# A change to a kernel

A Trainium2 kernel in Tile. Each change is traced through the code before it is run; then its result is given, and at the end why.

## The inputs

From the reference program:

~~~python
kernel_name = 'mk_gps_d2_gnn_r16_9b443a'
~~~

The reference program's inputs, by name, type and shape:

~~~text
x: float32 [625, 1024]
src: int32 [10000]
dst: int32 [10000]
L0_gnn_rms_w: float32 [1024]
L0_gnn_W_down: float32 [1024, 256]
L0_gnn_Wl: float32 [256, 256]
L0_gnn_Wr: float32 [256, 256]
L0_gnn_att: float32 [4, 64]
L0_gnn_W_up: float32 [256, 1024]
L0_mix_W_q: float32 [1024, 1024]
L0_mix_b_q: float32 [1024]
L0_mix_W_k: float32 [1024, 1024]
L0_mix_b_k: float32 [1024]
L0_mix_W_v: float32 [1024, 1024]
L0_mix_b_v: float32 [1024]
L0_mix_W_o: float32 [1024, 1024]
L0_mix_b_o: float32 [1024]
L0_ffn_w_gate: float32 [256, 1024]
L0_ffn_w_up: float32 [256, 1024]
L0_ffn_w_down: float32 [1024, 256]
L1_gnn_W_self0: float32 [1024, 1024]
L1_gnn_W_neigh0: float32 [1024, 1024]
L1_gnn_b0: float32 [1024]
L1_gnn_W_self1: float32 [1024, 1024]
L1_gnn_W_neigh1: float32 [1024, 1024]
L1_gnn_b1: float32 [1024]
L1_mix_Wq: float32 [1024, 1024]
L1_mix_bq: float32 [1024]
L1_mix_Wk: float32 [1024, 1024]
L1_mix_bk: float32 [1024]
L1_mix_Wv: float32 [1024, 1024]
L1_mix_bv: float32 [1024]
L1_mix_Wo: float32 [1024, 1024]
L1_mix_bo: float32 [1024]
L1_ffn_g1: float32 [1024]
L1_ffn_g2: float32 [1024]
L1_ffn_Wq: float32 [1024, 1024]
L1_ffn_Wkc: float32 [256, 1024]
L1_ffn_Wvc: float32 [256, 1024]
L1_ffn_Wo: float32 [1024, 1024]
L1_ffn_Wr: float32 [8, 1024]
L1_ffn_expert_bias: float32 [8]
L1_ffn_sW1: float32 [1024, 1024]
L1_ffn_sW2: float32 [1024, 1024]
L1_ffn_sW3: float32 [1024, 1024]
L1_ffn_eW1: float32 [8, 1024, 1024]
L1_ffn_eW2: float32 [8, 1024, 1024]
L1_ffn_eW3: float32 [8, 1024, 1024]
~~~

## The kernel

This version passes the check below. Parts that the changes do not touch are left out, as marked.

~~~python
from contextlib import ExitStack
import concourse.bass as bass
import concourse.tile as tile
from concourse import mybir
from concourse.masks import make_identity
from concourse._compat import with_exitstack
# ... lines 7 to 12 stand in the diff
AX = mybir.AxisListType
PSUM = bass.MemoryType.PSUM
DRAM = bass.MemoryType.DRAM
N = 625
NT = 5
P = 125
NP = 626
HN = 313
E = 10000
ET = E // P
EN = -(-E // 128)
EF = E // 128
ER = E - EF * 128
D = 1024
KC = D // 128
# ... lines 28 to 40 left out
def attempt(ctx: ExitStack, tc: tile.TileContext, w: dict, out: bass.AP, shifted: bool):
    nc = tc.nc
    const = ctx.enter_context(tc.tile_pool(name="const", bufs=1))
    dram = ctx.enter_context(tc.tile_pool(name="dram", bufs=1, space=DRAM))
    psums = []
    def ps1(name):
        pool, n = psums[-1]
        return pool.tile([128, 512], FP, tag="ps1", name=name, bufs=n)
    def ps2(name):
        return psums[-1][0].tile([128, 2, 512], FP, tag="ps2", name=name, bufs=3)
    ident = const.tile([128, 128], FP, name="ident")
    make_identity(nc, ident)
# ... lines 53 to 56 left out
    ones = const.tile([128, 128], FP, name="ones")
    nc.vector.memset(ones, 1.0)
# ... lines 59 to 62 left out
    inside = const.tile([128, 2], FP, name="inside")
    nc.vector.memset(inside, 1.0)
    def test(col, src, n, pool):
        p, f = src.shape
        lo = pool.tile([128, n], FP, tag="lo", name="lo", bufs=1)[0:p, 0:f]
        hi = pool.tile([128, n], FP, tag="hi", name="hi", bufs=1)[0:p, 0:f]
        nc.vector.tensor_scalar(lo, src, LEAST, None, op0=ALU.is_ge)
        nc.vector.tensor_scalar(hi, src, MOST, None, op0=ALU.is_le)
        nc.vector.tensor_tensor(lo, lo, hi, op=ALU.mult)
        nc.vector.tensor_reduce(inside[0:p, col:col + 1], lo, AX.X, ALU.min)
    turn = [0]
    def copy(dst, src):
        turn[0] ^= 1
        if turn[0]:
            nc.vector.tensor_copy(dst, src)
        else:
            nc.scalar.activation(dst, src, AF.Copy)
    def rows(pool, src, lo, n, tag, bufs=2):
        t = pool.tile([128, n], FP, tag=tag, name=tag, bufs=bufs)
        nc.sync.dma_start(out=t, in_=src[:, lo:lo + n].to_broadcast([128, n]))
        return t
    class Half:
        def __init__(self, pool, src, c, tag="w", padded=None):
            v = src.rearrange("(k p) n -> p k n", p=128)
            self.parts = []
            for i in range(2):
                t = pool.tile([128, 4, 512], FP, tag=tag, name="w", padded_shape=padded)
                nc.sync.dma_start(out=t, in_=v[:, 4 * i:4 * i + 4, c * 512:(c + 1) * 512])
                self.parts.append(t)
        def __call__(self, k, lo=0, n=512):
            return self.parts[k // 4][:, k % 4, lo:lo + n]
    def group(dst, pairs):
        for i, (lhsT, rhs) in enumerate(pairs):
            nc.tensor.matmul(dst, lhsT=lhsT, rhs=rhs, start=(i == 0), stop=(i == len(pairs) - 1))
    def feat(name, pairs):
        p = ps2(name)
        for h in range(2):
            group(p[:, h, :HN], [(a, b[:, h * HN:(h + 1) * HN]) for a, b in pairs])
        return p[:, :, :HN]
    def halves(ap):
        return ap.rearrange("p (h n) -> p h n", h=2)
    def nodes(t):
        return slice(t * P, (t + 1) * P)
    def pad(T):
        nc.vector.memset(T[:, :, N:NP], 0.0)
    def transpose_in(T, t, src, finish=None):
        for h in range(2):
            p = ps1("ptr").rearrange("p (c n) -> p c n", c=4)
            for c in range(4):
                k = 4 * h + c
                nc.tensor.transpose(p[:, c, :P], src[:, k * 128:(k + 1) * 128], ident[:P, :P])
            dst = T[:, 4 * h:4 * h + 4, nodes(t)]
            if finish is None:
                copy(dst, p[:, :, :P])
            else:
                finish(dst, p[:, :, :P], h)
    def rows_dma(eng, dst, src):
        eng.dma_start(out=dst[0:112], in_=src[0:112])
# ... lines 121 to 127 stand in the diff
            self.open = []
        def __call__(self, prep=None, pe=None, after=None, after2=None):
            if prep is not None:
                prep()
            for steps in self.open:
                if steps:
                    steps.pop(0)()
            self.open = [steps for steps in self.open if steps]
            if pe is not None:
                pe()
            self.open.append([f for f in (after, after2) if f is not None])
# ... lines 139 to 142 left out
    wpool = graph.enter_context(tc.tile_pool(name="w", bufs=6))
    big = graph.enter_context(tc.tile_pool(name="big", bufs=2))
    midp = graph.enter_context(tc.tile_pool(name="mid", bufs=4))
    mixed_up = graph.enter_context(ExitStack())
    mix = mixed_up.enter_context(tc.tile_pool(name="mix", bufs=1))
    hand = graph.enter_context(ExitStack())
    hand.enter_context(tc.manual_schedule(engines={
# ... lines 150 to 152 left out
    hold = {}
    def mid(shape, name):
        return midp.tile(shape, FP, tag="mid", name=name)
    def bigT(name):
        return big.tile([128, KC, NP], FP, tag="big", name=name, padded_shape=[128, KC, 640])
    class LinearAttention:
        def __init__(self, xnT, names, bq, work, rows_on):
            self.xnT, self.names, self.work, self.rows_on = xnT, names, work, rows_on
            self.bq = mix.tile([128, KC], FP, tag="bq", name="bq", bufs=2)
            rows_on.dma_start(out=self.bq, in_=bq)
            self.kv = []
        def bias(self, src, c, tag):
            t = mix.tile([128, 512], FP, tag=tag, name=tag, bufs=1)
            self.rows_on.dma_start(out=t, in_=src[:, c * 512:(c + 1) * 512].to_broadcast([128, 512]))
            return t
        def half(self, c):
            Wk, bk, Wv, bv = (w[n] for n in self.names[1:])
            self.wk, self.wv = Half(wpool, Wk, c), Half(wpool, Wv, c)
            self.bk, self.bv = self.bias(bk, c, "bk_t"), self.bias(bv, c, "bv_t")
            self.kf = mid([P, NT, 512], "kf")
            self.v = mid([P, NT, 4, 129], "v")
            nc.gpsimd.memset(self.v[:, :, :, 128:129], 1.0)
            self.kv.append(mix.tile([128, 4, 256], FP, tag="kv", name="kv", bufs=2))
        def key(self, t):
            kf, bk, wk = self.kf, self.bk, self.wk
            def pe():
                hold["pk", t] = ps1("pk")
                group(hold["pk", t][:P], [(self.xnT[:, k, nodes(t)], wk(k)) for k in range(KC)])
            def after():
                kb = mix.tile([P, 512], FP, tag="kb", name="kb", bufs=1)
                nc.vector.tensor_tensor(kb, hold.pop(("pk", t))[:P], bk[:P], op=ALU.add)
                ke = mix.tile([P, 512], FP, tag="ke", name="ke", bufs=1)
                nc.scalar.activation(ke, kb, AF.Exp)
                nc.scalar.activation(kb, kb, AF.Relu)
                hold["k", t] = ke, kb
            def after2():
                ke, kb = hold.pop(("k", t))
                nc.vector.scalar_tensor_tensor(kf[:, t, :], ke, 1.0, kb, op0=ALU.min, op1=ALU.add)
            do(None, pe, after, after2)
            self.work(6.9)
        def value(self, t):
            v, bv, wv = self.v, self.bv, self.wv
            def pe():
                hold["pv", t] = ps1("pv")
                group(hold["pv", t][:P], [(self.xnT[:, k, nodes(t)], wv(k)) for k in range(KC)])
            def after():
                nc.vector.tensor_tensor(v[:, t, :, 0:128],
                                        hold.pop(("pv", t))[:P].rearrange("p (a b) -> p a b", a=4),
                                        bv[:P].rearrange("p (a b) -> p a b", a=4), op=ALU.add)
            do(None, pe, after)
            self.work(6.9)
        def states(self):
            kf, v, kv = self.kf, self.v, self.kv[-1]
            def state(a):
                def pe():
                    hold["pkv", a] = ps1("pkv")
                    group(hold["pkv", a][:, :129], [(kf[:, t, a * 128:(a + 1) * 128], v[:, t, a, :])
                                                    for t in range(NT)])
                def after():
                    pkv = hold.pop(("pkv", a))
                    nc.vector.tensor_tensor(kv[:, a, 0:128], pkv[:, 0:128], blockmask, op=ALU.mult)
                    ks = mix.tile([128, 1], FP, tag="ks", name="ks", bufs=2)
                    nc.vector.tensor_copy(ks, pkv[:, 128:129])
                    nc.vector.tensor_scalar(kv[:, a, 128:256], blockmask, ks, None, op0=ALU.mult)
# ... lines 217 to 219 left out
        def query(self, m):
            if m % 4 == 0:
                self.wq = Half(wpool, w[self.names[0]], m // 4)
            wq = self.wq
            def pe():
                hold["pq"] = feat("pq", [(wq(k, m % 4 * 128, 128), self.xnT[:, k, :]) for k in range(KC)])
            def after():
                pq = hold["pq"]
                qe = mix.tile([128, NP], FP, tag="qe", name="qe", bufs=1)
                nc.scalar.activation(halves(qe), pq, AF.Exp, bias=self.bq[:, m:m + 1])
                qf = mix.tile([128, NP], FP, tag="qf", name="qf", bufs=2)
                nc.scalar.activation(halves(qf), pq, AF.Relu, bias=self.bq[:, m:m + 1])
                nc.vector.scalar_tensor_tensor(qf, qe, 1.0, qf, op0=ALU.min, op1=ALU.add)
                hold["qf", m] = qf
            do(None, pe, after)
            self.work(8.5)
        def answer(self, m, oT):
            kv, a = self.kv[m // 4], m % 4
            def pe():
                hold["pdo"] = [feat("pd", [(kv[:, a, 128:256], hold["qf", m])]),
                               feat("po", [(kv[:, a, 0:128], hold["qf", m])])]
            def after():
                pd, po = hold["pdo"]
                z = mix.tile([128, NP], FP, tag="qe", name="z", bufs=1)
                nc.vector.tensor_scalar(halves(z), pd, 1e-6, None, op0=ALU.add)
                nc.vector.reciprocal(z, z)
                nc.vector.tensor_tensor(halves(oT[:, m, :]), po, halves(z), op=ALU.mult)
            do(None, pe, after)
            self.work(3.5)
    with ExitStack() as st0:
        main = st0.enter_context(tc.tile_pool(name="l0", bufs=1))
        goT = main.tile([128, 2, N], FP, name="goT")
        xl1 = main.tile([P, NT, 4, 65], FP, name="xl1")
        table = dram.tile([128 * 3080, 4], FP, name="table")
        tview = table[0:N * N, :].rearrange("(u p d) h -> p u (d h)", u=NT, p=P)
        xnT = bigT("xnT")
        with ExitStack() as edges:
            pool = edges.enter_context(tc.tile_pool(name="l0e", bufs=1))
            psA = edges.enter_context(ExitStack())
            psums.append((psA.enter_context(tc.tile_pool(name="psA", bufs=1, space=PSUM)), 3))
            xin = big.tile([P, NT, D], FP, tag="big", name="xin")
# ... lines 261 to 263 left out
            for dst, name in ((si, "src"), (di, "dst")):
# ... lines 265 to 270 left out
            wd = wpool.tile([128, KC, 256], FP, tag="w", name="wd")
# ... lines 272 to 274 left out
            wlr = wpool.tile([128, 2, 512], FP, tag="w", name="wlr")
# ... lines 276 to 278 left out
            nc.scalar.dma_start(out=att, in_=w["att"].to_broadcast([128, 256]))
            places = pool.tile([128, NP], HF, name="places")
            nc.gpsimd.iota(places, pattern=[[1, NP]], base=0, channel_multiplier=0,
                           allow_small_or_imprecise_dtypes=True)
            none = pool.tile([128, 440], FP, name="none")
            nc.gpsimd.memset(none, FAR if shifted else 0.0)
# ... lines 285 to 289 left out
            def edge_numbers():
                for dst, src in ((sf, si), (df, di)):
                    nc.vector.memset(dst[:, EF:EN], -1.0)
                    nc.vector.tensor_copy(dst[:, 0:EF], src[:, 0:EF])
                    nc.vector.tensor_copy(dst[0:ER, EF:EN], src[0:ER, EF:EN])
                nc.vector.tensor_scalar(up, df, float(HN), None, op0=ALU.is_ge)
                nc.vector.scalar_tensor_tensor(dm, up, -float(HN), df, op0=ALU.mult, op1=ALU.add)
                nc.vector.tensor_scalar(up, up, 4095.0, 1.0, op0=ALU.mult, op1=ALU.add)
                row, col = (df, sf) if shifted else (sf, df)
                nc.vector.scalar_tensor_tensor(at, row, float(N), col, op0=ALU.mult, op1=ALU.add)
# ... lines 300 to 304 left out
            def one_hot():
                t = part["done"] + len(made_ahead)
                slot = ring[:, t % 10, :]
                od, os = slot[:, 0:HN + 1], slot[:, HN + 1:HN + 1 + NP]
                nc.vector.tensor_scalar(od, places[:, 0:HN + 1], dm[:, t:t + 1], up[:, t:t + 1],
                                        op0=ALU.is_equal, op1=ALU.mult)
                nc.vector.tensor_scalar(os, places, sf[:, t:t + 1], None, op0=ALU.is_equal)
                made_ahead.append((od, os))
            def count():
# ... lines 314 to 320 left out
                    hold["hot"] = made_ahead.pop(0)
                    part["done"] += 1
                def pe():
                    od, os = hold["hot"]
                    if t == lo:
                        part["pc"] = psums[-1][0].tile([128, NT, 512], FP, tag="pct", name="pct", bufs=1)
                    for j in range(NT):
                        nc.tensor.matmul(part["pc"][:P, j, :HN], lhsT=os[:, nodes(j)],
                                         rhs=od[:, :HN], start=(t == lo), stop=(t == hi - 1))
                def decode():
                    for j in range(0, NT, 2):
# ... lines 332 to 350 stand in the diff
            xlr = mid([P, NT, 512], "xlr")
            xl_d = dram.tile([N, 256], FP, name="xl_d")
            xr_d = dram.tile([N, 256], FP, name="xr_d")
            mv = pool.tile([P, NT, 2], FP, name="mv")
            rstd = pool.tile([P, NT], FP, name="rstd")
            r0 = pool.tile([P, NT], FP, name="r0")
            def norm(t):
                st = pool.tile([P, 2, 6], FP, tag="st", name="st", bufs=2)
                for h in range(2):
                    nc.vector.bn_stats(st[:, h, :], xin[:, t, h * 512:(h + 1) * 512])
# ... lines 361 to 364 left out
                nc.vector.tensor_scalar(xin[:, t, :], xin[:, t, :], mv[:, t, 0:1], rs,
                                        op0=ALU.subtract, op1=ALU.mult)
# ... lines 367 to 373 left out
            def down(t):
                def pe():
                    pd = hold["pd", t] = ps1("pxd").rearrange("p (c n) -> p c n", c=4)
                    for c in range(2):
                        group(pd[:, c, :P], [(wd[:, k, c * 128:(c + 1) * 128], xnT[:, k, nodes(t)])
                                             for k in range(KC)])
                def after():
                    hold["xdT", t] = pool.tile([128, 2, P], FP, tag="xdT", name="xdT", bufs=2)
                    nc.vector.tensor_copy(hold["xdT", t], hold.pop(("pd", t))[:, 0:2, :P])
                do(None, pe, after)
            def left_right(t):
                def pe():
                    hold["pl", t] = ps1("plr")
                    xdT = hold.pop(("xdT", t))
                    group(hold["pl", t][:P], [(xdT[:, k, :], wlr[:, k, :]) for k in range(2)])
                def after():
                    nc.scalar.activation(xlr[:, t, :], hold.pop(("pl", t))[:P], AF.Identity, scale=r0[:, t:t + 1])
                    rows_dma(nc.scalar, xl_d.rearrange("(t p) e -> t p e", p=P)[t], xlr[:, t, 0:256])
                    rows_dma(nc.gpsimd, xr_d.rearrange("(t p) e -> t p e", p=P)[t], xlr[:, t, 256:512])
# ... lines 393 to 398 left out
            nc.vector.tensor_tensor(wd[:, 4:KC, :], wd[:, 4:KC, :],
                                    rw[:, 4:KC].unsqueeze(2).to_broadcast([128, 4, 256]), op=ALU.mult)
# ... lines 401 to 416 left out
            ring = big.tile([128, 10, 940], BF, tag="big", name="ring", padded_shape=[128, 10, 1024])
# ... lines 418 to 420 left out
            nc.sync.dma_start(out=table.rearrange("(p a b) h -> p a (b h)", p=128, a=28),
                              in_=none.unsqueeze(1).to_broadcast([128, 28, 440]))
            def score(dst, m, n, p):
                nc.vector.scalar_tensor_tensor(m, m, 0.2, m, op0=ALU.mult, op1=ALU.max)
                nc.vector.tensor_tensor(m, m, att[0:p].unsqueeze(1).to_broadcast([p, n, 256]), op=ALU.mult)
                nc.vector.tensor_reduce(dst, m.rearrange("p t (h e) -> p t h e", h=4), AX.X, ALU.add)
                if not shifted:
# ... lines 428 to 433 left out
            def gather(g, j):
# ... lines 435 to 437 left out
                if j < n:
                    for dst, src, ix in ((ab[g][0], xl_d, si), (ab[g][1], xr_d, di)):
                        nc.gpsimd.indirect_dma_start(
                            out=dst[0:p, j, :], out_offset=None, in_=src[:, :],
# ... lines 442 to 455 left out
            own = pool.tile([P, NT, 4], FP, name="own")
            diagonal = table[0:N * (N + 1), :].rearrange("(s d) h -> s d h", d=N + 1)[:, 0, :]
            def self_loops(t):
                m = pool.tile([P, 1, 256], FP, tag="xd", name="gs", bufs=1)
                nc.vector.tensor_tensor(m[:, 0, :], xlr[:, t, 0:256], xlr[:, t, 256:512], op=ALU.add)
                score(own[:, t:t + 1, :], m, 1, P)
                nc.vector.tensor_copy(xl1[:, t, :, 0:64], xlr[:, t, 0:256].rearrange("p (h e) -> p h e", h=4))
                rows_dma(nc.scalar, diagonal[nodes(t), :], own[:, t, :])
# ... lines 464 to 480 left out
            for c in range(2):
# ... lines 482 to 490 left out
                states.append(lin.states())
# ... lines 492 to 498 left out
            psB = ctx.enter_context(tc.tile_pool(name="psB", bufs=1, space=PSUM, reuse_waits="tile"))
            psums.append((psB, 2))
            oT = bigT("oT")
            wo, raw = [], []
# ... lines 503 to 521 left out
        xpool = ctx.enter_context(tc.tile_pool(name="xpool", bufs=1, side="right", reuse_waits="tile"))
        x = xpool.tile([P, NT, D], FP, name="x")
        late = st0.enter_context(tc.tile_pool(name="l0r", bufs=1, reuse_waits="tile"))
# ... lines 525 to 537 left out
            def after():
                nc.vector.tensor_scalar(wmean, hold["pm"][:, 0:3], 1.0 / (256 * D), 1e-5, op0=ALU.mult, op1=ALU.max)
                nc.vector.reciprocal(wscale, wmean)
# ... lines 541 to 554 left out
                        nc.tensor.matmul(hold["px", t][:P, c, :], lhsT=oT[:, k, nodes(t)], rhs=wo[c](k),
                                         start=(k == 0), stop=False)
# ... lines 557 to 572 left out
                sc = mix.tile([P, NP], FP, tag="qe", name="sc", bufs=1)[:, 0:N].unsqueeze(2)
# ... lines 574 to 592 left out
            def after():
                pg4 = hold["pg"]
                nc.vector.tensor_scalar(dens[:, t, :], pg4[:P, :, 64], 1e-16 if shifted else 1e-30, None, op0=ALU.add)
                den = late.tile([P, 4], FP, tag="den", name="den", bufs=2)
                nc.vector.reciprocal(den, dens[:, t, :])
                go = hold["go"] = late.tile([P, 4, 64], FP, tag="go", name="go", bufs=1)
                nc.vector.tensor_tensor(go, pg4[:P, :, 0:64],
                                        den.unsqueeze(2).to_broadcast([P, 4, 64]), op=ALU.mult)
# ... lines 601 to 607 left out
            def after():
                nc.scalar.activation(goT[:, :, nodes(t)], hold["pt"][:, 0:2, :P], AF.Copy)
            do(None, pe, after)
        def up_again(t):
            px = hold.pop(("px", t))
            def pe():
                for c in range(2):
                    for k in range(2):
                        nc.tensor.matmul(px[:P, c, :], lhsT=goT[:, k, nodes(t)],
                                         rhs=wu[:, k, c * 512:(c + 1) * 512], start=False, stop=(k == 1))
            def after():
                nc.vector.tensor_tensor(x[:, t, :].rearrange("p (c n) -> p c n", c=2), px[:P],
                                        x[:, t, :].rearrange("p (c n) -> p c n", c=2), op=ALU.add)
# ... lines 621 to 623 left out
        mv1 = mix.tile([P, NT, 2], FP, name="mv1")
        rs1 = mix.tile([P, NT], FP, name="rs1")
# ... lines 626 to 634 left out
        def quantise(dst, src, r):
            nc.vector.tensor_reduce(r, src, AX.X, ALU.max, apply_absolute_value=True)
# ... lines 637 to 639 left out
            nc.vector.tensor_scalar(dst, src, sx, MAGIC, op0=ALU.mult, op1=ALU.add)
        def ffn(t):
            room = late.tile([128, 1536], FP, tag="room", name="room", bufs=1)
            xq = room[:P, 0:D]
            qT = room[:, D:D + KC * 64].bitcast(BF).rearrange("p (k n) -> p k n", k=KC)
            sg = room[:P, 0:256]
            hT = room[:, 256:384].bitcast(BF).rearrange("p (k n) -> p k n", k=2)
            def p1():
                stats(t, mv0, rs0)
                nc.vector.tensor_scalar(xq, x[:, t, :], mv0[:, t, 0:1], rs0[:, t:t + 1],
                                        op0=ALU.subtract, op1=ALU.mult)
                quantise(xq, xq, rx[:, t:t + 1])
            def f1():
                def pe():
                    for h in range(2):
                        p = ps1("ptr").rearrange("p (c n) -> p c n", c=4)
                        for c in range(4):
                            k = 4 * h + c
                            nc.tensor.transpose(p[:, c, :P], xq[:, k * 128:(k + 1) * 128], ident[:P, :P])
                        nc.vector.tensor_scalar(qT[:, 4 * h:4 * h + 4, 0:P], p[:, :, :P], MAGIC, None,
                                                op0=ALU.subtract)
                do(None, pe)
            def f2():
                def pe():
                    hold["pgu"] = ps1("pgu")
                    group(hold["pgu"][:P], [(qT[:, k, 0:P], gu[:, k, :]) for k in range(KC)])
                def after():
                    pgu = hold["pgu"]
                    rgu = late.tile([P, 2], FP, tag="rgu", name="rgu", bufs=2)
                    nc.vector.tensor_scalar(rgu, wmean[:P, 0:2], rx[:, t:t + 1], None, op0=ALU.mult)
                    nc.vector.tensor_scalar(rgu[:, 0:1], rgu[:, 0:1], 0.5, None, op0=ALU.mult)
                    nc.scalar.activation(sg, pgu[:P, 0:256], AF.Tanh, scale=rgu[:, 0:1])
                    nc.vector.scalar_tensor_tensor(sg, sg, 1.0, pgu[:P, 0:256], op0=ALU.add, op1=ALU.mult)
                    nc.vector.tensor_tensor(rgu[:, 1:2], rgu[:, 0:1], rgu[:, 1:2], op=ALU.mult)
                    nc.vector.scalar_tensor_tensor(sg, pgu[:P, 256:512], rgu[:, 1:2], sg, op0=ALU.mult, op1=ALU.mult)
                    quantise(sg, sg, rh[:, t:t + 1])
                do(None, pe, after)
            def f3():
                def pe():
                    hold["ph"] = ps1("phT").rearrange("p (c n) -> p c n", c=4)
                    for c in range(2):
                        nc.tensor.transpose(hold["ph"][:, c, :P], sg[:, c * 128:(c + 1) * 128], ident[:P, :P])
                def after():
                    nc.vector.tensor_scalar(hT[:, :, 0:P], hold["ph"][:, 0:2, :P], MAGIC, None, op0=ALU.subtract)
                do(None, pe, after)
            def f4():
                def pe():
                    hold["pdn"] = [ps1("pdn") for c in range(2)]
                    for c in range(2):
                        group(hold["pdn"][c][:P], [(hT[:, k, 0:P], dn[:, k, c * 512:(c + 1) * 512])
                                                   for k in range(2)])
                def after():
                    rd = late.tile([P, 1], FP, tag="rd", name="rd", bufs=2)
                    nc.vector.tensor_scalar(rd, wmean[:P, 2:3], rh[:, t:t + 1], None, op0=ALU.mult)
                    for c in range(2):
                        xc = x[:, t, c * 512:(c + 1) * 512]
                        nc.vector.scalar_tensor_tensor(xc, hold["pdn"][c][:P], rd, xc, op0=ALU.mult, op1=ALU.add)
                do(None, pe, after)
            def p5():
                stats(t, mv1, rs1)
                nc.vector.tensor_scalar(xq, x[:, t, :], mv1[:, t, 0:1], rs1[:, t:t + 1],
                                        op0=ALU.subtract, op1=ALU.mult)
# ... lines 702 to 730 left out
        for p in range(NT + 2):
# ... lines 732 to 744 left out
            if p == 0:
                xnT1 = bigT("xnT1")
                nc.gpsimd.memset(xnT1[:, :, N:NP], 0.0)
# ... lines 748 to 751 left out
            for t in range(2 * p, min(2 * p + 2, NT)):
                for c in range(2):
                    xc = x[:, t, c * 512:(c + 1) * 512]
                    nc.vector.tensor_tensor(xc, xc, bo[c][:P], op=ALU.add)
# ... lines 756 to 762 left out
                spacer(p, 1)
            if p < NT:
                turn_sums(p)
            if 1 <= p <= NT:
                made_of[p - 1][3]()
            do()
            if p < NT:
                up_again(p)
            if 1 <= p <= NT:
                made_of[p - 1][4]()
        for f, t in kv_pieces:
# ... lines 774 to 793 stand in the diff
    for f in states[0]:
        f()
    lin1.value(0)
    degrees()
# ... lines 798 to 805 stand in the diff
        f()
    xnh = []
    for m in range(KC):
        if m + 1 < KC:
# ... lines 810 to 820 stand in the diff
        for t in range(NT):
            nc.gpsimd.tensor_tensor(x[:, t, :], x[:, t, :], b_t[:P], op=ALU.add)
    meanT = []
    for k in range(KC):
# ... lines 825 to 834 stand in the diff
        if m % 4 == 0:
            ws, wn = Half(wpool, w["W_self0"], m // 4), Half(wpool, w["W_neigh0"], m // 4)
            hT.append(mid([128, 4, NP], "hT"))
        a = m % 4
        def pe():
            hold["ph"] = feat("ph", [(ws(k, a * 128, 128), xnT1[:, k, :]) for k in range(KC)]
                              + [(wn(k, a * 128, 128), meanT[k // 4][:, k % 4, :]) for k in range(KC)])
# ... lines 842 to 863 stand in the diff
        g = g_t[:, which, 4 * h:4 * h + 4].unsqueeze(2).to_broadcast([128, 4, n])
        nc.vector.tensor_tensor(dst, src, g, op=ALU.mult)
    g_t = few.tile([128, 2, KC], FP, name="g_t")
    nc.gpsimd.dma_start(out=g_t[:, 0, :], in_=w["g1"])
    nc.gpsimd.dma_start(out=g_t[:, 1, :], in_=w["g2"])
    zero = pool.tile([128, 256], FP, name="zero")
    nc.gpsimd.memset(zero, 0.0)
    for k in range(4):
        nc.gpsimd.dma_start(out=rows_d[N:N + 1, k * 256:(k + 1) * 256], in_=zero[0:1, :])
    for b in range(NB_MIN, NB):
        nc.gpsimd.dma_start(out=y_d[b * 128:(b + 1) * 128, :].rearrange("p (a n) -> p a n", a=4),
                            in_=zero.unsqueeze(1).to_broadcast([128, 4, 256]))
    nxT = pool.tile([128, KC, NP], FP, name="nxT")
    nc.gpsimd.memset(nxT[:, :, N:NP], 0.0)
    mv2 = few.tile([P, NT, 2], FP, name="mv2")
    rs2 = few.tile([P, NT], FP, name="rs2")
    r1 = few.tile([P, NT], FP, name="r1")
    r2 = few.tile([P, NT], FP, name="r2")
    def norm_rows(t):
# ... lines 883 to 887 left out
        nc.scalar.activation(rs, mv2[:, t, 1:2], AF.Sqrt, bias=eps_ln[:P], scale=1.0)
        nc.vector.reciprocal(rs, rs)
        nc.vector.scalar_tensor_tensor(rr, mv2[:, t, 1:2], rs, rs, op0=ALU.mult, op1=ALU.mult)
        nc.scalar.activation(rr, rr, AF.Sqrt, bias=eps_6[:P], scale=1.0)
        nc.vector.reciprocal(rr, rr)
        nc.vector.tensor_tensor(rr, rr, rs, op=ALU.mult)
        xs = hold["xs", t] = pool.tile([P, D], FP, tag="xs", name="xs", bufs=2)
        nc.vector.tensor_scalar(xs, x[:, t, :], mv2[:, t, 0:1], rr, op0=ALU.subtract, op1=ALU.mult)
    def turn_rows(T, t, which):
        xs = hold.pop(("xs", t))
# ... lines 898 to 918 stand in the diff
    wkc = wpool.tile([128, KC, 256], FP, tag="w", name="wkc")
    nc.sync.dma_start(out=wkc, in_=w["Wkc"].rearrange("(k p) n -> p k n", p=128))
    wvc = wpool.tile([128, KC, 256], FP, tag="w", name="wvc")
    nc.sync.dma_start(out=wvc, in_=w["Wvc"].rearrange("(k p) n -> p k n", p=128))
    wq = [Half(wpool, w["Wq"], c) for c in range(2)]
    def value(t):
        def pe():
            hold["pv"] = ps1("pvc")
            group(hold["pv"][:P, :256], [(nxT[:, k, nodes(t)], wvc[:, k, :]) for k in range(KC)])
        do(None, pe, lambda: copy(vc[:, t, :], hold["pv"][:P, :256]))
    def in_halves(name, pairs, dst):
        def piece(h):
            def pe():
                if h == 0:
                    hold[name] = ps2(name)
                group(hold[name][:, h, :HN], [(a, b[:, h * HN:(h + 1) * HN]) for a, b in pairs])
            do(None, pe, (lambda: copy(halves(dst), hold[name][:, :, :HN])) if h else None)
        return piece
    def query(head, a):
        dst = qT[head % 2][:, a, :]
        return in_halves(f"pq{a}", [(wq[head // 2](k, (2 * (head % 2) + a) * 128, 128), nxT[:, k, :])
                                    for k in range(KC)], dst)
    qT = []
    for i in range(2):
        qT.append(mid([128, 2, NP], "qT"))
    keys = [in_halves(f"pkc{a}", [(wkc[:, k, a * 128:(a + 1) * 128], nxT[:, k, :]) for k in range(KC)],
# ... lines 945 to 950 stand in the diff
    turn_rows(nxT, NT - 1, 0)
    for t in range(3):
        value(t)
    keys[0](1)
    keys[1](1)
    do()
    nc.vector.tensor_copy(kcT[:, :, N:NP], kcT[:, :, 0:1])
    q0[0](1)
    q0[1](0)
    q0[1](1)
# ... lines 961 to 963 left out
    pT = big.tile([128, NT, D], FP, tag="big", name="pT")[:P, :, 0:NP]
    nc.gpsimd.memset(pT[:, :, N:NP], 0.0)
    def score(head, t):
        q = qT[head % 2]
        def pe():
            psc = hold["psc", t] = ps2("psc")
            for h in range(2):
                group(psc[:P, h, :HN], [(q[:, a, nodes(t)], kcT[:, a, h * HN:(h + 1) * HN]) for a in range(2)])
        def after():
            psc = hold.pop(("psc", t))[:P, :, :HN]
            mx = pool.tile([P, 1], FP, tag="mx", name="mx", bufs=2)
            nc.vector.tensor_reduce(mx, psc, AX.XY, ALU.max)
            nc.vector.tensor_scalar(mx, mx, -1.0 / 16.0, None, op0=ALU.mult)
            pr = pool.tile([P, NP], FP, tag="pr", name="pr", bufs=3)
            den = pool.tile([P, 1], FP, tag="den", name="den", bufs=3)
            nc.scalar.activation(halves(pr), psc, AF.Exp, bias=mx, scale=1.0 / 16.0, accum_out=den)
            hold["pr", t] = pr, den
        def after2():
            pr, den = hold["pr", t]
            nc.vector.tensor_tensor(den, den, pr[:, N:NP], op=ALU.subtract)
# ... lines 984 to 986 left out
    def turn_scores(t):
        def pe():
            pr, _ = hold.pop(("pr", t))
            pp = hold["pp"] = [ps1("ppT").rearrange("p (c n) -> p c n", c=4) for i in range(2)]
            for s in range(NT):
                nc.tensor.transpose(pp[s // 4][:P, s % 4, :P], pr[:, nodes(s)], ident[:P, :P])
        def after():
            pp = hold["pp"]
            nc.vector.tensor_copy(pT[:, 0:4, nodes(t)], pp[0][:P, :, :P])
            nc.scalar.activation(pT[:, 4, nodes(t)], pp[1][:P, 0, :P], AF.Copy)
        do(None, pe, after)
    def attend(head, a):
        def pe():
            hold["po", a] = feat("po", [(vc[:, s, a * 128:(a + 1) * 128], pT[:, s, :]) for s in range(NT)])
        do(None, pe, lambda: copy(halves(aT[:, 2 * head + a, :]), hold["po", a]))
# ... lines 1002 to 1020 left out
    wo = [Half(wpool, w["Wo"], c) for c in range(2)]
# ... lines 1022 to 1024 left out
    pool = ctx.enter_context(tc.tile_pool(name="exp", bufs=1, reuse_waits="tile"))
    tT = bigT("tT")
    nc.gpsimd.memset(tT[:, :, N:NP], 0.0)
# ... lines 1028 to 1030 left out
    def project(t):
        def prep():
            xs = hold["X", t] = pool.tile([128, D], FP, tag="yb", name="X", bufs=2)[:P]
            nc.vector.tensor_scalar(xs, x[:, t, :], mv2[:, t, 0:1], rs2[:, t:t + 1],
                                    op0=ALU.subtract, op1=ALU.mult)
        def pe():
            hold["pX", t] = ps2("pX2")
            for c in range(2):
                group(hold["pX", t][:P, c, :], [(aT[:, k, nodes(t)], wo[c](k)) for k in range(KC)])
        def after():
            X, pX = hold["X", t], hold.pop(("pX", t))
            Xv = X.rearrange("p (c n) -> p c n", c=2)
            nc.vector.tensor_tensor(Xv, pX[:P], Xv, op=ALU.add)
            xs = hold["xs", t] = pool.tile([128, D], FP, tag="xg", name="xs", bufs=2)[:P]
            rr = r2[:, t:t + 1]
            nc.scalar.activation(xs, X, AF.Square, accum_out=rr)
            nc.scalar.activation(rr, rr, AF.Sqrt, bias=eps_6[:P], scale=1.0 / D)
            nc.vector.reciprocal(rr, rr)
            nc.vector.tensor_scalar(xs, X, rr, None, op0=ALU.mult)
            rows_dma(nc.scalar, rows_d[nodes(t), :], xs)
            nc.gpsimd.tensor_tensor(x[:, t, :], x[:, t, :], X, op=ALU.add)
# ... lines 1052 to 1054 left out
    turn_rows(tT, 0, 1)
    for t in range(2, NT):
        project(t)
        turn_rows(tT, t - 1, 1)
    hT = bigT("hT")
    sw13 = [None, None]
    def hidden_halves(m):
        if m % 4 == 0:
            sw13[:] = [Half(wpool, w["sW1"], m // 4), Half(wpool, w["sW3"], m // 4)]
        w1, w3 = sw13
        def piece(h):
            def pe():
                if h == 0:
                    hold["p13"] = [ps2("p1"), ps2("p3")]
                for p, wt in zip(hold["p13"], (w1, w3)):
                    group(p[:, h, :HN], [(wt(k, m % 4 * 128, 128), tT[:, k, h * HN:(h + 1) * HN])
                                         for k in range(KC)])
            def after():
                p1_, p3_ = hold["p13"]
                sg = pool.tile([128, 2, HN], FP, tag="su", name="sg", bufs=2)
                nc.scalar.activation(sg, p1_[:, :, :HN], AF.Sigmoid)
                nc.vector.tensor_tensor(sg, p1_[:, :, :HN], sg, op=ALU.mult)
                nc.vector.tensor_tensor(halves(hT[:, m, :]), p3_[:, :, :HN], sg, op=ALU.mult)
# ... lines 1078 to 1085 left out
    turn_rows(tT, NT - 1, 1)
    h0(1)
    eb_t = pool.tile([P, NE], FP, name="eb_t")
    nc.gpsimd.dma_start(out=eb_t, in_=w["expert_bias"].to_broadcast([P, NE]))
    lg = pool.tile([P, NT, NE], FP, name="lg")
    lgT = pool.tile([NE, NP], FP, name="lgT")
    def logits():
        hold["plT"] = ps2("plgT")
        for h in range(2):
            group(hold["plT"][:NE, h, :HN], [(wr[:, k, :], tT[:, k, h * HN:(h + 1) * HN]) for k in range(KC)])
    def turn_logits():
        pl = hold["pl"] = ps1("plg")
        for t in range(NT):
            nc.tensor.transpose(pl[:P, t * NE:(t + 1) * NE], lgT[:, nodes(t)], ident[:NE, :NE])
# ... lines 1100 to 1102 left out
    before = pool.tile([P, P], FP, name="before")
# ... lines 1104 to 1184 left out
    nc.vector.tensor_tensor(rank, rank, first_blk.unsqueeze(1).to_broadcast([P, NT, NE]), op=ALU.add)
# ... lines 1186 to 1255 left out
        py = ps2("pyb")
# ... lines 1257 to 1261 left out
    sw2 = [big.tile([128, 5, D], FP, tag="big", name="sw2"), gpool.tile([128, 3, D], FP, tag="CT", name="sw2b")]
# ... lines 1263 to 1282 left out
    with tc.manual_schedule(engines={mybir.EngineType.PE, mybir.EngineType.DVE, mybir.EngineType.Pool}):
# ... lines 1284 to 1291 left out
        def shared(t):
            for c in range(2):
# ... lines 1294 to 1296 left out
                xc = x[:, t, c * 512:(c + 1) * 512]
# ... lines 1298 to 1388 left out
~~~

## The check

Each version is built for the chip and then run in the instruction-level simulator with its race detector on. The run must end, and the outputs must be finite and agree with the reference within bounds. A version can fail by a data race, a semaphore race, a deadlock, NaN or inf, wrong values, a read of memory that it has not written, or a refusal by the build. The simulator fills memory that was never written with NaN and refuses most reads of bytes that still belong to an earlier tile. Tile gives a tile its slot at its first write; tiles of one tag take their slots in the order in which the code first writes them, while other ready work may be reordered; a deadlock over slots is found when the kernel is built. The race detector takes semaphore waits and drains, with what follows from them, as order. Queue order serves between TensorE's matmuls and transposes, except in the row-tile case below; on another engine it does not order a compute instruction's write after an earlier compute instruction's read, whatever the distance. It also counts as data races, when nothing orders them, two engines on one PSUM bank and 32-partition quadrant, reads included; two matmuls from different row tiles of one tiling mode into one bank and quadrant; and two Pool instructions in which different Q7 cores both read or both write the same 16 partitions, the cores being counted from each operand's start partition. A wait on an engine's compute instruction covers its earlier compute instructions. Most reads of SBUF or PSUM bytes last written under another tensor's name are refused, padding included.

## Change 1, to the kernel above

~~~diff
--- before.py
+++ after.py
@@ -7,6 +7,7 @@
 FP = mybir.dt.float32
 BF = mybir.dt.bfloat16
 HF = mybir.dt.float16
+FR = mybir.dt.float32r
 I32 = mybir.dt.int32
 AF = mybir.ActivationFunctionType
 ALU = mybir.AluOpType
@@ -121,7 +122,8 @@
         eng.dma_start(out=dst[112:P], in_=src[112:P])
     graph = ctx.enter_context(ExitStack())
     gpool = graph.enter_context(tc.tile_pool(name="graph", bufs=1))
-    CT = gpool.tile([P, NT, NP], FP, tag="CT", name="CT")
+    CTr = gpool.tile([P, NT, NP], FP if shifted else FR, tag="CT", name="CT")
+    CT = CTr if shifted else CTr.bitcast(FP)
     xrows = w["x"].rearrange("(t p) d -> t p d", p=P)
     class Stream:
         def __init__(self):
@@ -332,19 +334,20 @@
                         js = slice(j, min(j + 2, NT))
                         n = js.stop - j
                         low, high, v = CT[:, js, 0:HN], CT[:, js, HN:NP], part["pc"][:P, js, :HN]
+                        low_r, high_r = CTr[:, js, 0:HN], CTr[:, js, HN:NP]
                         u = pool.tile([P, 2, HN], FP, tag="u", name="u", bufs=1)[:, 0:n, :]
                         nc.vector.tensor_scalar(u, v, 1728.0, BIG, op0=ALU.subtract, op1=ALU.add)
                         nc.vector.tensor_scalar(u, u, BIG, None, op0=ALU.subtract)
                         if lo == 0:
-                            nc.vector.tensor_tensor(low, v, u, op=ALU.subtract)
-                            nc.vector.tensor_scalar(high, u, 1.0 / 4096, None, op0=ALU.mult)
+                            nc.vector.tensor_tensor(low_r, v, u, op=ALU.subtract)
+                            nc.vector.tensor_scalar(high_r, u, 1.0 / 4096, None, op0=ALU.mult)
                         else:
-                            nc.vector.scalar_tensor_tensor(high, u, 1.0 / 4096, high, op0=ALU.mult, op1=ALU.add)
+                            nc.vector.scalar_tensor_tensor(high_r, u, 1.0 / 4096, high, op0=ALU.mult, op1=ALU.add)
                             nc.vector.tensor_tensor(u, v, u, op=ALU.subtract)
-                            nc.vector.tensor_tensor(low, low, u, op=ALU.add)
+                            nc.vector.tensor_tensor(low_r, low, u, op=ALU.add)
                     if hi == EN:
                         for s in range(NT):
-                            nc.vector.tensor_tensor(CT[:, s, nodes(s)], CT[:, s, nodes(s)], ident[:P, :P],
+                            nc.vector.tensor_tensor(CTr[:, s, nodes(s)], CT[:, s, nodes(s)], ident[:P, :P],
                                                     op=ALU.add)
                 do(prep, pe, decode if t == hi - 1 else None)
                 return True
@@ -774,20 +777,36 @@
             getattr(lin1, f)(t)
         test(0, dens.rearrange("p t h -> p (t h)"), 4 * NT, late)
         do.flush()
-    dinv = mix.tile([P, NP], FP, tag="qe", name="dinv", bufs=1)
+    few = ctx.enter_context(tc.tile_pool(name="few", bufs=1, side="right", reuse_waits="tile"))
+    sage = mixed_up.enter_context(tc.tile_pool(name="sage", bufs=1, reuse_waits="tile"))
+    dinv = sage.tile([128, NP], FP, name="dinv")
+    dinvT = few.tile([P, NT], FP, name="dinvT")
     b0_t = mix.tile([128, KC], FP, tag="bq", name="b0_t", bufs=2)
     nc.gpsimd.dma_start(out=b0_t, in_=w["b0"])
     def degrees():
         for t in range(NT):
-            nc.vector.tensor_tensor(CT[:, t, nodes(t)], CT[:, t, nodes(t)], ident[:P, :P], op=ALU.subtract)
+            nc.vector.tensor_tensor(CTr[:, t, nodes(t)], CT[:, t, nodes(t)], ident[:P, :P], op=ALU.subtract)
         def pe():
             pdeg = hold["pdeg"] = ps2("pdeg")
             for h in range(2):
-                group(pdeg[:P, h, :HN], [(ones[:P, :P], CT[:, s, h * HN:(h + 1) * HN]) for s in range(NT)])
+                group(pdeg[:, h, :HN], [(ones[:P, :], CT[:, s, h * HN:(h + 1) * HN]) for s in range(NT)])
         def after():
-            nc.vector.tensor_scalar(halves(dinv), hold["pdeg"][:P, :, :HN], 1.0, None, op0=ALU.max)
+            nc.vector.tensor_scalar(halves(dinv), hold["pdeg"][:, :, :HN], 1.0, None, op0=ALU.max)
+            if not shifted:
+                most = sage.tile([128, 1], FP, name="most")
+                nc.vector.tensor_reduce(most, dinv, AX.X, ALU.max)
+                nc.vector.tensor_scalar(inside[:, 1:2], most, 4095.0, None, op0=ALU.is_le)
             nc.vector.reciprocal(dinv, dinv)
+            own = mix.tile([P, NP], FP, tag="qe", name="own", bufs=1)[:, 0:N].rearrange("p (t n) -> p t n", t=NT)
+            nc.vector.tensor_tensor(own, dinv[:P, 0:N].rearrange("p (t n) -> p t n", t=NT),
+                                    ident[:P, :P].unsqueeze(1).to_broadcast([P, NT, P]), op=ALU.mult)
+            nc.vector.tensor_reduce(dinvT, own, AX.X, ALU.add)
         do(None, pe, after)
+    def split(src, high, low):
+        nc.scalar.activation(high, src, AF.Copy)
+        if not shifted:
+            nc.vector.tensor_tensor(low, src, high.bitcast(FP), op=ALU.subtract)
+    NUM = FP if shifted else FR
     states = [lin1.states()]
     lin1.half(1)
     lin1.key(0)
@@ -798,8 +817,6 @@
     for t in range(1, NT):
         lin1.key(t)
         lin1.value(t)
-        nc.vector.tensor_tensor(CT[:, t, :], CT[:, t, :], dinv, op=ALU.mult)
-    nc.vector.tensor_tensor(CT[:, 0, :], CT[:, 0, :], dinv, op=ALU.mult)
     oT = bigT("oT1")
     lin1.query(0)
     for f in lin1.states():
@@ -810,11 +827,15 @@
             lin1.query(m + 1)
         lin1.answer(m, oT)
         if m < 2:
-            xh = mid([P, NT, 512], "xnh")
+            parts = [midp.tile([P, NT, 512], NUM, tag="mid", name="xnh")]
+            parts.append(sage.tile([P, NT, 512], NUM, name="xnl") if m else
+                         midp.tile([P, NT, 512], NUM, tag="mid", name="xnl"))
             for t in range(NT):
-                nc.vector.tensor_scalar(xh[:, t, :], x[:, t, m * 512:(m + 1) * 512], mv1[:, t, 0:1],
+                xh = mix.tile([P, 512], FP, tag=("kb", "ke")[t % 2], name="xh", bufs=1)
+                nc.vector.tensor_scalar(xh, x[:, t, m * 512:(m + 1) * 512], mv1[:, t, 0:1],
                                         rs1[:, t:t + 1], op0=ALU.subtract, op1=ALU.mult)
-            xnh.append(xh)
+                split(xh, parts[0][:, t, :], parts[1][:, t, :])
+            xnh.append(parts[0:1] if shifted else parts)
     for name in ("b1", "L1_bo"):
         b_t = mix.tile([128, D], FP, tag="kv", name="b_t", bufs=2)
         nc.gpsimd.dma_start(out=b_t, in_=w[name].to_broadcast([128, D]))
@@ -825,10 +846,16 @@
         if k % 4 == 0:
             meanT.append(mid([128, 4, NP], "meanT"))
         def pe():
-            hold["pa"] = feat("pa", [(xnh[k // 4][:, s, k % 4 * 128:k % 4 * 128 + 128], CT[:, s, :])
-                                     for s in range(NT)])
+            p = hold["pa"] = ps2("pa")
+            for h in range(2):
+                group(p[:, h, 0:HN + 1], [(xp[:, s, k % 4 * 128:k % 4 * 128 + 128],
+                                           CTr[:, s, h * (HN - 1):h * (HN - 1) + HN + 1])
+                                          for xp in xnh[k // 4] for s in range(NT)])
         def after(k=k):
-            copy(halves(meanT[k // 4][:, k % 4, :]), hold["pa"])
+            m = meanT[k // 4][:, k % 4, :]
+            for h in range(2):
+                nc.vector.tensor_tensor(m[:, h * HN:(h + 1) * HN], hold["pa"][:, h, h:h + HN],
+                                        dinv[:, h * HN:(h + 1) * HN], op=ALU.mult)
         do(None, pe, after)
     hT = []
     for m in range(KC):
@@ -842,22 +869,24 @@
         def after(m=m):
             nc.scalar.activation(halves(hT[m // 4][:, m % 4, :]), hold["ph"], AF.Relu, bias=b0_t[:, m:m + 1])
         do(None, pe, after)
-    z = big.tile([P, NT, D], FP, tag="big", name="z")
-    for c in range(2):
+    z, ws, wo = [], [], []
+    def neighbours(c):
+        zc = big.tile([P, 2, NT, 512], NUM, tag="big", name="z")
+        z.append(zc)
         wn1 = Half(wpool, w["W_neigh1"], c)
+        ws.append(Half(wpool, w["W_self1"], c))
+        wo.append(Half(wpool, w["L1_Wo"], c))
         for t in range(NT):
             def pe():
                 hold["pz"] = ps1("pz")
                 group(hold["pz"][:P], [(hT[k // 4][:, k % 4, nodes(t)], wn1(k)) for k in range(KC)])
-            def after(t=t, c=c):
-                copy(z[:, t, c * 512:(c + 1) * 512], hold["pz"][:P])
+            def after(t=t):
+                split(hold["pz"][:P], zc[:, 0, t, :], zc[:, 1, t, :])
             do(None, pe, after)
-    ws = [Half(wpool, w["W_self1"], c) for c in range(2)]
-    wo = [Half(wpool, w["L1_Wo"], 0), Half(midp, w["L1_Wo"], 1, tag="mid", padded=[128, 4, 645])]
+    neighbours(0)
     mixed_up.close()
     rows_d = dram.tile([N + 1, D], FP, name="rows_d")
     y_d = dram.tile([128 * NB, D], FP, name="y_d")
-    few = ctx.enter_context(tc.tile_pool(name="few", bufs=1, reuse_waits="tile"))
     attn = ctx.enter_context(ExitStack())
     pool = attn.enter_context(tc.tile_pool(name="attn", bufs=1, reuse_waits="tile"))
     def by_gain(dst, src, which, h, n):
@@ -898,21 +927,26 @@
         do(None, lambda: transpose_in(T, t, xs, lambda dst, src, h: by_gain(dst, src, which, h, P)))
     def last_of(t, c):
         def pe():
-            hold["px"] = ps1("px3")
-            group(hold["px"][:P], [(hT[k // 4][:, k % 4, nodes(t)], ws[c](k)) for k in range(KC)]
-                  + [(oT[:, k, nodes(t)], wo[c](k)) for k in range(KC)]
-                  + [(CT[:, s, nodes(t)], z[:, s, c * 512:(c + 1) * 512]) for s in range(NT)])
+            p = hold["px"] = ps2("px3")
+            group(p[:P, 0, :], [(hT[k // 4][:, k % 4, nodes(t)], ws[c](k)) for k in range(KC)]
+                  + [(oT[:, k, nodes(t)], wo[c](k)) for k in range(KC)])
+            group(p[:P, 1, :], [(CTr[:, s, nodes(t)], z[c][:, i, s, :]) for i in range(1 if shifted else 2)
+                                for s in range(NT)])
         def after():
             xc = x[:, t, c * 512:(c + 1) * 512]
-            nc.vector.tensor_tensor(xc, hold["px"][:P], xc, op=ALU.add)
+            nc.vector.tensor_tensor(xc, hold["px"][:P, 0, :], xc, op=ALU.add)
+            nc.vector.scalar_tensor_tensor(xc, hold["px"][:P, 1, :], dinvT[:, t:t + 1], xc,
+                                           op0=ALU.mult, op1=ALU.add)
         do(None, pe, after)
     for t in range(NT):
         last_of(t, 0)
+    neighbours(1)
+    for t in range(NT):
+        last_of(t, 1)
         if t:
             norm_rows(t - 1)
-        last_of(t, 1)
-        if t:
-            turn_rows(nxT, t - 1, 0)
+        if t > 1:
+            turn_rows(nxT, t - 2, 0)
     kvc = mid([128, 2 * NP + NT * 256], "kvc")
     kcT = kvc[:, 0:2 * NP].rearrange("p (a n) -> p a n", a=2)
     vc = kvc[:P, 2 * NP:].rearrange("p (t e) -> p t e", t=NT)
@@ -945,6 +979,7 @@
                       kcT[:, a, :]) for a in range(2)]
     q0 = [query(0, a) for a in range(2)]
     keys[0](0)
+    turn_rows(nxT, NT - 2, 0)
     norm_rows(NT - 1)
     keys[1](0)
     q0[0](0)
~~~

### Trace

1. Hunks in order.
- Adds `FR`.
- CT becomes `CTr`, float32r when not shifted, with an fp32 bitcast `CT`; tag "CT" is unchanged.
- `decode` writes through `low_r`, `high_r` and `CTr`.
- `few` moves earlier and to the right side. New pool `sage` holds `dinv` on 128 partitions, `most` and one `xnl`. `dinvT` goes in `few`, `own` in tag "qe". `split` and `NUM` are new.
- The scaling of CT by dinv is removed.
- `xnh` becomes a high and low pair, with scratch in tags "kb"/"ke".
- The mean matmul uses 314 columns and is scaled on evacuation.
- z becomes two "big" tiles made by `neighbours(c)`; `ws` and `wo` come from wpool.
- `last_of` uses both banks of a ps2 tile.
- `turn_rows` lags one step further, with one call moved after `keys[0](0)`.

2. Writers of CT. Is every byte that a float32r matmul reads written as float32r? `low_r` covers columns 0:313 and `high_r` 313:626, for j = 0, 2, 4 (js 0:2, 2:4, 4:5). The diagonal add and the diagonal subtract in `degrees` also write `CTr`. Reads through `CT` alias the same tile, so no other tensor's name appears. The pad column 625 comes from `high_r`. Numbers stay whole counts, and `most` against 4095.0 guards their size.

3. `degrees`. `ones[:P, :]` is [125,128] and the moving operand [125,313], so the output has 128 partitions, which `hold["pdeg"][:, :, :HN]` reads. `dinv` is [128,626], split 2 x 313 by `halves`. `most` is [128,1] and goes to `inside[:, 1:2]`, also [128,1]. Other uses of that column are left out. `own` is [125,626] cut to 625 = 5 x 125. The product with the broadcast identity keeps dinv[t*125+p], and the reduction gives [125,5], which fits `dinvT`. The Python name `own` is local to `after`, so the earlier `own` survives.

4. Does `dinv` normalise the right axis? CT has source on partitions and destination on columns. `degrees` sums over partitions per column; the mean scales columns by `dinv`, and `last_of` scales output rows, which are destinations t*125+p, by `dinvT[:, t:t + 1]`. This agrees with the removed column scaling, and nothing printed later expects scaled CT.

5. Columns of the mean. h=0 reads 0:314 and takes 0:313. h=1 starts at 312 and ends at 626, and takes offsets 1:314, which are columns 313..625. Each output is 314 fp32 = 1256 bytes in its own bank. Column 313 of h=0 is written and ignored. The even width suits float32r; both operands are `NUM` and `CTr`, the same dtype in each attempt.

6. Tag "mid", 4 slots. kf and v of both halves have been read by the PE steps of `lin1.states()` before the answer loop, so four slots come free. m=0 takes xnh and xnl, m=1 takes xnh, and its xnl sits in `sage`: three slots. meanT[0] takes the fourth. meanT[1] is first written after the k=4 matmuls, when xnh[0]'s pair has been read by k=0..3: one slot. hT[0] takes the other, and hT[1] takes xnh[1]'s slot, read up to k=7. No tile waits on a later reader. Sizes: 2560 words against 2580 for v.

7. Scratch "kb"/"ke". Each is [P,512] with one buffer, the shape that `key` used; all keys end before the answer loop. `split` reads xh on ScalarE and VectorE; the reuse two trips later is ordered by Tile's release. In the shifted attempt `parts[1]` is never written and is dropped by `parts[0:1]`.

8. `split` legality. A Copy on ScalarE from SBUF or PSUM into SBUF is plain. The subtraction has one PSUM input at most (pz). Both engines read the pz bank, but VectorE needs `high`, so the accesses are ordered.

9. Tag "big", 2 slots. z is 2*5*512*4 = 20480 bytes, equal to 8*640*4. xnT1 and oT1 are live; z[0] is first written after the hT loop has read xnT1 for the last time. Could z[1] need oT1's slot, while `last_of(t, 1)` still reads oT? `neighbours(1)` follows all five `last_of(t, 0)`, whose matmuls are the only readers of z[0]; the slot of z[0] comes free, so no cycle.

10. wpool, 6 slots. `neighbours(0)` loads wn1, ws and wo: 6 tiles. `neighbours(1)` loads 6 more; wn1 was last read in the first call, and ws[0] and wo[0] in `last_of(t, 0)`, all written earlier in the code.

11. `mixed_up.close()` comes while the last `after` of `neighbours(0)` is still queued. That step touches pz and zc, in psB and big, not `mix` or `sage`. `dinv` and `b0_t` have had their last reads emitted by then, and `dinvT` is in `few`, which stays open. `sage` is opened after `mix` on the left and popped before it; `few` lies above x on the right.

12. `last_of`. The fp32 group goes to bank 0 and the float32r group to bank 1, each with its own start, so no group clears the other's bits. ps2 has 3 buffers of 2 banks plus two ps1: 8 banks. In the not-shifted attempt the second group reads z halves 0 and 1; shifted reads half 0 only, which is what it writes. The stationary slice has 125 float32r columns, an odd count; the Trainium skill does not say that this is refused.

13. `turn_rows` and `xs`, 2 buffers. Trips: t=1 norm 0; t=2 norm 1, turn 0; t=3 norm 2, turn 1; t=4 norm 3, turn 2. After `keys[0](0)`, turn 3 and then norm 4. At most two xs are live. `norm_rows(t - 1)` follows the `do` in `last_of(t, 1)`, by which the second add to x[t-1] has been emitted. `keys[0](0)` reads columns 0:313, inside blocks 0..2, already turned; `q0[0](0)` likewise. The second halves come after turn 4.

14. Space. `sage` adds about 12.8 KB per partition after the l0 and late tiles (xl1 5200, goT 5000, room 6144 and more) are gone. The total cannot be formed from printed lines, but the freed tiles outweigh the growth.

15. Weighing. No race, stale read or slot cycle follows from the printed lines. The riskiest new access is z[1]'s reuse of a big slot, closed by placing `neighbours(1)` after every `last_of(t, 0)`. What remains is a possible build rule on the odd float32r stationary width, and the space total. The forecast is a pass.

Verdict before the run: it passes the check (chance of passing: 75 in 100).

### Result

The version passed the check. It also gave the right result on a Trainium2 chip.

## Why change 1 passed

A near version read memory that it had not written, or went out of bounds:

~~~text
RuntimeError: Attempt to read data for sbuf tensor nxT_4813 (id: 416) accessed memory that's potentially conflicting with
  - bv_t_3690 (line 167, id: 326)
~~~

From that version to this one:

~~~diff
--- before.py
+++ after.py
@@ -980,4 +980,5 @@
     q0 = [query(0, a) for a in range(2)]
     keys[0](0)
+    turn_rows(nxT, NT - 2, 0)
     norm_rows(NT - 1)
     keys[1](0)
~~~

The easiest break was the later lag of the row turns. In the loop over `last_of(t, 1)`, `turn_rows(nxT, t - 2, 0)` runs only under `if t > 1`, so t = 2, 3, 4 turn blocks 0, 1, 2. The later `turn_rows(nxT, NT - 1, 0)` turns block 4. Block 3, columns 375:500, is written only by the added `turn_rows(nxT, NT - 2, 0)`, placed before `norm_rows(NT - 1)`.

The near version lacked exactly that line. Columns 375:500 of `nxT` had no writer, and its bytes still belonged to an earlier tile: the message names `nxT_4813` against `bv_t_3690`, a tile of `mix`, which `mixed_up.close()` had released. The message does not name the reader. It is likely `keys[0](1)`, whose half covers columns 313:626.

In the passing order, `keys[0](0)`, `keys[1](0)` and `q0[0](0)` read only 0:313, inside blocks 0 to 2, and the second halves come after blocks 3 and 4 are written.

The deciding rule, that most reads of bytes still held by an earlier tile are refused, comes from the check's text and the message. The passing version also gave the right result on the chip.

The trace in hindsight. Step 13 decided it: it listed turns 0, 1 and 2 in the loop, then "After `keys[0](0)`, turn 3 and then norm 4", and matched the first halves to blocks 0..2. A recount agrees, with at most two `xs` live. One clause is false: step 9 calls the matmuls of `last_of(t, 0)` the only readers of z[0], but in the not-shifted attempt the subtraction in `split` also reads its high half through `high.bitcast(FP)`. Those reads are emitted before the matmuls, so the slot still comes free and the conclusion of step 9 holds.

Step 15 named the reuse of a "big" slot by z[1] as the riskiest access; the near run shows that the turn of block 3 was the fragile place.

The result settles the doubts on the odd float32r width of 125 in step 12 and on the space total in step 14: the version was built and passed. Step 2 on `most` as a guard rests on left-out readers of `inside`, as step 3 says.

To carry over. When a software-pipelined loop is given one more step of lag, list which block each trip writes, and check that every block dropped from the loop is written afterwards and before the first read that covers its columns.
